# A change to a kernel

A Trainium2 kernel in raw Bass. Each change is traced through the code before it is run; then its result is given, and at the end why.

## The inputs

From the reference program:

~~~python
kernel_name = 'mk_decoder_postln_d2_seqx_r8_508bc6'
~~~

The reference program's inputs, by name, type and shape:

~~~text
x: float32 [8, 128, 256]
ctx_2048: float32 [8, 128, 256]
itok_BxS_0_1023: int32 [8, 128]
mask_BxSxS2_ff0: float32 [8, 128, 128]
L0_attn_Wq: float32 [256, 256]
L0_attn_Wk: float32 [256, 64]
L0_attn_Wv: float32 [256, 64]
L0_attn_Wo: float32 [256, 256]
L0_attn_bo: float32 [256]
L0_xattn_W_kvc: float32 [256, 64]
L0_xattn_W_dq: float32 [256, 96]
L0_xattn_W_uq: float32 [96, 2048]
L0_xattn_W_qr: float32 [96, 1024]
L0_xattn_W_uk: float32 [64, 2048]
L0_xattn_W_kr: float32 [64, 64]
L0_xattn_W_uv: float32 [64, 2048]
L0_xattn_W_o: float32 [2048, 256]
L0_ffn_w_gate: float32 [16, 256]
L0_ffn_wg: float32 [16, 256, 176]
L0_ffn_wu: float32 [16, 256, 176]
L0_ffn_wd: float32 [16, 176, 256]
L0_ffn_sg: float32 [256, 352]
L0_ffn_su: float32 [256, 352]
L0_ffn_sd: float32 [352, 256]
L1_attn_W_qkv: float32 [8192, 256]
L1_attn_W_z: float32 [4096, 256]
L1_attn_W_b: float32 [32, 256]
L1_attn_W_a: float32 [32, 256]
L1_attn_W_out: float32 [256, 4096]
L1_attn_conv_w: float32 [8192, 4]
L1_attn_dt_bias: float32 [32]
L1_attn_A_log: float32 [32]
L1_attn_norm_w: float32 [128]
L1_xattn_wq: float32 [256, 256]
L1_xattn_bq: float32 [256]
L1_xattn_wk: float32 [256, 256]
L1_xattn_bk: float32 [256]
L1_xattn_wv: float32 [256, 256]
L1_xattn_bv: float32 [256]
L1_xattn_wo: float32 [256, 256]
L1_xattn_bo: float32 [256]
L1_ffn_W_gate: float32 [16, 256]
L1_ffn_W_qkv: float32 [768, 256]
~~~

## The kernel

This version passes the check below. Parts that the changes do not touch are left out, as marked.

~~~python
from contextlib import ExitStack
import numpy as np
import concourse.bass as bass
from concourse import mybir
F32 = mybir.dt.float32
BF16 = mybir.dt.bfloat16
I32 = mybir.dt.int32
ALU = mybir.AluOpType
ACT = mybir.ActivationFunctionType
AX = mybir.AxisListType
B, S, D = 8, 128, 256
P = 128
DC = D // P
# ... lines 14 to 18 left out
def at(i, per, n):
    return i * per + n
# ... lines 21 to 34 left out
    def sb(self, name, shape, dt=F32):
        return self.ctx.enter_context(self.nc.sbuf_tensor(f"{self.tag}_{name}", shape, dt))
    def bank(self, name, dt=F32):
# ... lines 38 to 41 left out
def four(ap):
    return ap.rearrange("p (h n) -> p h n", h=4)
# ... lines 44 to 61 left out
    link(pool.affine_select(out=tile, in_=tile, compare_op=ALU.not_equal, fill=1.0, base=0,
                            pattern=[[-1, P]], channel_multiplier=1))
class Attention:
    def __init__(self, ph, name, width, banks, pbuf, ptbuf, stats, out, ident):
        self.width, self.out, self.ident = width, out, ident
        self.S, self.PT, self.O = banks
# ... lines 68 to 77 left out
    def on_tensor(self, pe, i, scores, values):
        w = self.width + 1
        for s in range(QUADS + 2):
            if s < QUADS:
                if s >= 1:
                    pe.wait_ge(self.shifted, at(i, QUADS, s))
                scores(s, self.S).then_inc(self.scores_ready, 1)
# ... lines 85 to 102 left out
    def on_scalar(self, act, i):
        for s in range(QUADS + 1):
            if s >= 1:
# ... lines 106 to 109 left out
                act.activation(self.pt[:, n % 2], four(self.PT[:, :]), ACT.Copy).then_inc(self.pt_copied, 1)
            if s < QUADS:
                act.wait_ge(self.shifted, at(i, QUADS, s + 1))
                act.activation(self.p[:, s % 2], self.p[:, s % 2], ACT.Exp).then_inc(self.exp_ready, 1)
            yield
    def on_vector(self, dve, i):
        w = self.width + 1
        for s in range(QUADS + 2):
            if s < QUADS:
# ... lines 119 to 124 left out
                dve.tensor_tensor(self.p[:, s % 2], four(self.S[:, :]), along(self.stats[:, 4 * s:4 * s + 4], P),
                                  ALU.subtract).then_inc(self.shifted, 1)
# ... lines 127 to 135 left out
class LayerNorm:
# ... lines 137 to 146 left out
    def on_vector(self, dve, i, out, x, y):
        link = Linked(dve, self.step, self.DVE_STEPS, i)
# ... lines 149 to 163 left out
        dve.tensor_scalar(out, self.r[:, :], col(5), self.rstd[:, 2:3], ALU.subtract, ALU.mult).then_inc(self.done, 1)
# ... lines 165 to 168 left out
LAT, QLAT, ROPE, XHD = 64, 96, 64, 128
LOOKBACK = 8
PAIRS = H // 2
class Layer0Lane:
    def __init__(self, nc, ctx, sems, n, ident):
        self.n = n
        ph = Phase(nc, f"a{n}", ctx, sems)
        sb = ph.sb
# ... lines 177 to 202 left out
        self.M, self.S, self.T, self.O = (ph.bank(k) for k in "MSTO")
        self.ln1, self.ln2 = LayerNorm(ph, "ln1"), LayerNorm(ph, "ln2")
        banks = (self.S, self.T, self.O)
# ... lines 206 to 208 left out
        self.x_loaded, self.ctx_loaded, self.x2_stored, self.x2_free = (
            ph.sem(k) for k in "x_loaded ctx_loaded x2_stored x2_free".split())
# ... lines 211 to 222 left out
def layer0_attention(nc, sems, d, x_src, x_dst):
    ctx = ExitStack()
    with ctx:
        ph = Phase(nc, "a", ctx, sems)
        sb, sem = ph.sb, ph.sem
# ... lines 228 to 241 left out
        factors_loaded, weights = sem("factors_loaded"), sem("weights")
        pool_step, consts = sem("pool_step"), sem("consts")
# ... lines 244 to 248 left out
        def _(sp):
            for k in factors:
                sp.dma_start(w[k][:], d[k]).then_inc(factors_loaded, 16)
            for k in shapes:
                if k not in factors:
                    sp.dma_start(w[k][:], d[k]).then_inc(weights, 16)
            for L in lanes:
                sp.dma_start(L.xt[:, :], batch(x_src, L.n)).then_inc(L.x_loaded, 16)
                sp.dma_start(L.ct[:, :], batch(d["ctx"], L.n)).then_inc(L.ctx_loaded, 16)
                sp.sem_inc(L.x2_free, 1)
            for i in range(0, B // LANES - 1):
# ... lines 260 to 262 left out
                for L in lanes:
                    sp.wait_ge(L.ln1.step, at(i, L.ln1.DVE_STEPS, 1))
                    sp.dma_start(L.xt[:, :], batch(x_src, (i + 1) * LANES + L.n)).then_inc(L.x_loaded, 16)
# ... lines 266 to 270 left out
        def _(pool):
# ... lines 272 to 288 left out
            pool.sem_inc(consts, 1)
            pool.wait_ge(weights, 16 * (len(shapes) - len(factors)))
# ... lines 291 to 301 left out
        def _(pe):
            pe.wait_ge(factors_loaded, 16 * len(factors))
            for h in range(H):
                bank, at0 = (lanes[0].M, lanes[1].M)[h // 8], (h % 8) * LAT
# ... lines 306 to 311 left out
            pe.wait_ge(weights, 16 * (len(shapes) - len(factors)))
            pe.wait_ge(consts, 1)
            pe.wait_ge(products_copied, 6)
            def start_batch(i, L):
                pe.wait_ge(L.x_loaded, at(i, 16, 16))
# ... lines 317 to 344 left out
            def lane_program(i, L, more):
# ... lines 346 to 400 left out
                for half, bank in enumerate((L.M, L.S)):
                    for n in range(4):
                        pair = 4 * half + n
# ... lines 404 to 407 left out
                for pair in range(PAIRS):
                    if pair % 4 == 0:
                        pe.wait_ge(L.latT_ready, at(i, 2, pair // 4 + 1))
# ... lines 411 to 420 left out
        def _(act):
            act.wait_ge(products_ready, 1)
            for k, bank in enumerate((lanes[0].M, lanes[1].M)):
                act.activation(wabs[:, 4 * k:4 * k + 4, :], four(bank[0:QLAT, :]), ACT.Copy).then_inc(products_copied, 1)
# ... lines 425 to 427 left out
            def start_batch(i, L):
                act.wait_ge(L.xcT_ps, i + 1)
                act.activation(L.xcT[:, :, :], four(L.M[:, :]), ACT.Copy).then_inc(L.xcT_ready, 1)
# ... lines 431 to 439 left out
            def lane_program(i, L, more):
# ... lines 441 to 461 left out
                for half, bank in enumerate((L.M, L.S)):
                    act.wait_ge(L.latT_ps, at(i, 2, half + 1))
                    act.activation(L.latT[:, 4 * half:4 * half + 4, :], four(bank[:, :]), ACT.Copy).then_inc(L.latT_ready, 1)
# ... lines 465 to 478 left out
        def _(dve):
            dve.wait_ge(weights, 16 * (len(shapes) - len(factors)))
            dve.wait_ge(consts, 1)
# ... lines 482 to 532 left out
def layout_layer0_attention(inp):
# ... lines 534 to 540 left out
    wqk = np.stack([plain, swap]).reshape(2, DC, P, 4, P).transpose(2, 0, 1, 3, 4)
# ... lines 542 to 569 left out
EXPERTS, TOP, INNER = 16, 4, 176
# ... lines 571 to 573 left out
HALF = B // 2
TOKENS = HALF * S
PARTS = 3
def layer0_experts(nc, sems, d, x_src, x_dst):
    ctx = ExitStack()
    with ctx:
        ph = Phase(nc, "b", ctx, sems)
        sb, sem = ph.sb, ph.sem
# ... lines 582 to 586 left out
        before = sb("before", [P, EXPERTS, EXPERTS])
# ... lines 588 to 596 left out
        parts = sb("parts", [P, HALF, P // EXPERTS, EXPERTS], BF16)
        partsT = sb("partsT", [P, TOKENS], BF16)
        zeros = sb("zeros", [P, TOKENS], BF16)
# ... lines 600 to 607 left out
        G, U, R, Y = (G0, G1), (U0, U1), (R0, R1), (Y0, Y1)
# ... lines 609 to 617 left out
        def _(sp):
            sp.dma_start(xt[:, :, :], x_src.rearrange("b p c -> p b c")).then_inc(s["x_loaded"], 16)
            sp.dma_start(wgate[:], d["wgate"]).then_inc(s["weights"], 16)
            for n, loaded in enumerate(group_loaded):
# ... lines 622 to 624 left out
                if n == 0:
                    sp.wait_ge(s["pool_step"], 6)
# ... lines 627 to 629 left out
            for i in range(0, 2):
                sp.wait_ge(s["xo_ready"], at(i, HALF, HALF))
                sp.dma_start(x_dst[bass.ds(i * HALF, HALF)].rearrange("b p c -> p b c"), xo[:, :, :]).then_inc(s["stored"], 16)
# ... lines 633 to 635 left out
        def _(pool):
# ... lines 637 to 649 left out
            pool.sem_inc(s["consts"], 1)
        @block.tensor
        def _(pe):
            pe.wait_ge(s["pool_step"], 2)
            pe.wait_ge(s["x_loaded"], 16)
            for h in range(2):
                for m in range(DC):
# ... lines 657 to 659 left out
                    last.then_inc(s["xT_ps"], 1)
            pe.wait_ge(s["weights"], 16)
# ... lines 662 to 667 left out
            pe.wait_ge(s["consts"], 1)
# ... lines 669 to 710 left out
        def _(act):
            for h in range(2):
                for m in range(DC):
                    act.wait_ge(s["xT_ps"], DC * h + m + 1)
# ... lines 715 to 718 left out
            for i in range(0, 2):
                act.wait_ge(s["route_step"], at(i, ROUTE, 2))
                act.activation(prob[:, 0], prob[:, 0], ACT.Exp).then_inc(s["exp_ready"], 1)
# ... lines 722 to 733 left out
                act.wait_ge(s["ln_step"], at(i, LN, LN - 1))
                act.activation(c[:, 6, :], c[:, 6, :], ACT.Sqrt).then_inc(s["rms_ready"], 1)
        @block.vector
        def _(dve):
            dve.wait_ge(s["consts"], 1)
            dve.wait_ge(s["logits_ready"], 1)
            dve.sem_inc(s["y_free"], 2)
            for i in range(0, 2):
# ... lines 742 to 761 left out
                dve.tensor_copy(parts[:, :, 2, :], route[:, 0]).then_inc(s["route_step"], 1)
# ... lines 763 to 776 left out
                for k in range(2):
                    dve.tensor_tensor(res[:, 2 * k:2 * k + 2, :], xt[:, bass.ds(i * HALF + 2 * k, 2), :],
                                      Y[k][:, :].rearrange("p (b n) -> p b n", b=2), ALU.add).then_inc(s["y_free"], 1)
# ... lines 780 to 802 left out
    return dict(wgate=inp["L0_ffn_w_gate"].T.reshape(DC, P, EXPERTS).transpose(1, 0, 2), wup=wup,
                wdown=down.reshape(ECH, P, D).transpose(1, 0, 2))
KEY_HEADS, VAL_HEADS, DK, TAPS = 16, 32, 128, 4
HB = 4
KB = HB // 2
ROUNDS = VAL_HEADS // HB
AHEAD = 3
ITEMS = HB * B
QK = 2 * KB
CHUNKS = QK + HB
# ... lines 813 to 816 left out
def layer1_delta_rule(nc, sems, d, x_src, x_dst):
    ctx = ExitStack()
    with ctx:
        ph = Phase(nc, "c", ctx, sems)
        sb, sem = ph.sb, ph.sem
        ident = sb("ident", [P, P])
        identb = sb("identb", [P, P], BF16)
        tri = sb("tri", [P, P])
# ... lines 825 to 827 left out
        wba = sb("wba", [P, DC, 2 * VAL_HEADS])
        bias = sb("bias", [P, 2, VAL_HEADS])
        normw = sb("normw", [P, 1])
        wqk = sb("wqk", [P, QK, DC * P])
        wv = sb("wv", [P, HB, DC * P])
        wcqk = sb("wcqk", [P, QK, TAPS])
        wcv = sb("wcv", [P, HB, TAPS])
        wz = sb("wz", [P, DC, HB * P])
        wout = sb("wout", [P, HB, D])
        acc = sb("acc", [P, B, D])
# ... lines 838 to 845 stand in the diff
        sq = sb("sq", [P, 2, B, S])
        root = sb("root", [P, KB, 2, B])
        nrm = sb("nrm", [P, 3, KB, 2, B])
        qinv = sb("qinv", [P, 2, KB, B])
        cj = sb("cj", [P, HB, B])
        V = sb("V", [P, HB, B, S])
        NP = sb("NP", [P, HB, B, 2, S])
        A = sb("A", [P, BL, BL])
        sm = A[:, :, :].rearrange("p a b -> p (a b)").rearrange("p (k b h) -> p k b h", k=4, b=B)
        T = sb("T", [P, BL, BL])
        T0 = sb("T0", [P, BL, BL], BF16)
# ... lines 857 to 862 stand in the diff
        yT = sb("yT", [P, 2, HB, S])
# ... lines 864 to 871 stand in the diff
            var_ready f_step y_scaled yT_ps yT_ready out_ps acc_step
            ln_step ln_log ln_rstd xo_ready stored""".split()
        s = {n: sem(n) for n in names}
        quads = [(h, q) for h in range(HB) for q in range(2)]
        units = [(h, 2 * u) for h in range(HB) for u in range(B // 2)]
        UNITS = len(units)
        flat = lambda ap: ap.rearrange("p a b -> p (a b)")
# ... lines 879 to 884 stand in the diff
            a, b = ((6, 7), (4, 5), (6, 4), (5, 6), (4, 5), (6, 7), (0, 1), (2, 3))[m]
            return banks[a], banks[b]
        def rr(t, h, q):
            return t[:, h, 4 * q:4 * q + 4]
        @block.sync
        def _(sp):
            for dst, k in ((wba, "wba"), (bias, "bias"), (normw, "normw")):
                sp.dma_start(dst[:], d[k]).then_inc(s["weights"], 16)
            sp.dma_start(acc[:, :, :], x_src.rearrange("b p c -> p b c")).then_inc(s["x_loaded"], 16)
            def load(dst, name, r, loaded):
                sp.dma_start(dst[:], d[name][bass.ds(r, 1)].rearrange("a p m n -> (a p) m n")).then_inc(s[loaded], 16)
            def load_qk(r):
                load(wqk, "wqk", r, "qk_loaded")
                load(wcqk, "wcqk", r, "qk_loaded")
            def load_v(r):
                load(wv, "wv", r, "v_loaded")
                load(wcv, "wcv", r, "v_loaded")
            def gather(i):
                for k in range(KB):
                    sp.wait_ge(s["NP_ready"], at(i, ITEMS, (k + 1) * HALF_ITEMS))
                    for r in range(NBL):
                        rows = slice(BL * r, BL * r + BL)
                        sp.dma_start(blocks[0, r, k * HALF_ITEMS:(k + 1) * HALF_ITEMS].rearrange("t j i -> j t i"),
                                     NP[rows, 2 * k:2 * k + 2, :, 0, rows].rearrange("p h b i -> p (h b) i")).then_inc(s["blocks_out"], 16)
                sp.wait_ge(s["blocks_out"], at(i, BLOCKS_OUT, BLOCKS_OUT))
                sp.dma_start(A[:, :, :], blocks[0].rearrange("r t j i -> (r t) j i")).then_inc(s["gathered"], 16)
# ... lines 911 to 916 stand in the diff
                sp.wait_ge(s["T_out"], at(i, 16, 16))
# ... lines 918 to 929 stand in the diff
            load_qk(1)
# ... lines 931 to 936 stand in the diff
                load(wz, "wz", i + 1, "z_loaded")
                sp.wait_ge(s["cv_ready"], at(i + 1, CHUNKS, QK))
                load_qk(i + 2)
                gather(i + 1)
                sp.wait_ge(s["out_ps"], at(i, B, B))
                load(wout, "wout", i + 1, "out_loaded")
            scatter(ROUNDS - 1)
            for b in range(B):
                sp.wait_ge(s["xo_ready"], b + 1)
                sp.dma_start(x_dst[bass.ds(b, 1)].rearrange("a p c -> p a c"), acc[:, bass.ds(b, 1), :]).then_inc(s["stored"], 16)
            sp.wait_ge(s["stored"], 16 * B)
        @block.gpsimd
        def _(pool):
            link = Linked(pool, s["pool_step"])
            fill_identity(pool, link, ident[:, :])
            link(pool.tensor_copy(identb[:, :], ident[:, :]))
            link(pool.memset(tri[:, :], 1.0))
            link(pool.affine_select(out=tri[:, :], in_=tri[:, :], compare_op=ALU.is_ge, fill=0.0, base=0,
# ... lines 955 to 959 left out
            link(pool.memset(T0[:, :, :], 0.0))
            link(pool.affine_select(out=T0[:, :, :], in_=T0[:, :, :], compare_op=ALU.not_equal, fill=1.0, base=0,
                                    pattern=[[1, BL], [-1, BL]], channel_multiplier=0))
# ... lines 963 to 968 stand in the diff
                    pool.wait_ge(s["C_ready"], at(i, 8, n + 1))
                    pool.tensor_tensor(rr(V, h, q), rr(Y, h, q), rr(Y, h, q), ALU.mult).then_inc(s["csq_ready"], 1)
            for i in range(0, ROUNDS):
                round_(i)
        @block.tensor
        def _(pe):
            pe.wait_ge(s["consts"], 1)
            pe.wait_ge(s["x_loaded"], 16)
            for b in range(B):
                bank = banks[b // 2]
# ... lines 979 to 981 left out
                last.then_inc(s["xT_ps"], 1)
            pe.wait_ge(s["weights"], 48)
            pe.wait_ge(s["xT_copied"], 4)
            for b in range(B):
                for c in range(DC):
# ... lines 987 to 993 stand in the diff
                    pe.wait_ge(s["qk_loaded"], at(r, 32, 32))
                if m == QK:
                    pe.wait_ge(s["v_loaded"], at(r, 32, 32))
                    pe.wait_ge(s["E_ready"], at(r, ITEMS, ITEMS))
                if m == QK + 1:
                    pe.wait_ge(s["NP_ready"], at(r, ITEMS, ITEMS))
                if m < 2 and not first:
                    used, per = (("z_ready", B), ("V_ready", 2 * HB))[m]
                    pe.wait_ge(s[used], at(r, per, 0))
                if 2 <= m < QK:
                    pe.wait_ge(s["pad_ready"], at(r, 2 * CHUNKS, 2 * m))
                for q in range(2):
                    for c in range(DC):
                        last = pe.matmul(four(pair[q][:, :]), w[:, c * P:(c + 1) * P], xT[:, c, 4 * q:4 * q + 4, :],
                                         start=c == 0, stop=c == DC - 1)
                last.then_inc(s["proj_ready"], 1)
            def norms(r, m):
                if m == 0:
                    pe.wait_ge(s["pad_ready"], at(r, 2 * CHUNKS, 2))
                pe.wait_ge(s["sq_ready"], at(r, QK, m + 1))
                for b in range(B):
                    last = pe.matmul(banks[7][:, m * B + b:m * B + b + 1], sq[:, m % 2, b, :], ones[:, :], start=True, stop=True)
                last.then_inc(s["norms_ps"], 1)
            def gcrow(i, n):
                h, q = order[n]
# ... lines 1019 to 1030 stand in the diff
                bank = banks[6 + u % 2]
                if u == 0:
                    pe.wait_ge(s["root_ready"], at(i, 1, 1))
                if u >= 2:
# ... lines 1035 to 1039 left out
            def values(i, n):
                pe.wait_ge(s["silu_ready"], at(i, CHUNKS, QK + n + 1))
                if n == 0:
                    pe.wait_ge(s["pad_ready"], at(i, 2 * CHUNKS, 2 * (QK + 1)))
                for q in range(2):
                    if n >= 1:
                        pe.wait_ge(s["V_ready"], at(i, 2 * HB, 2 * n - 1 + q))
# ... lines 1047 to 1049 left out
            def out_gate(i, b):
                if b == 0:
                    pe.wait_ge(s["z_loaded"], at(i, 16, 16))
                    pe.wait_ge(s["pad_ready"], at(i, 2 * CHUNKS, 2 * (QK + 2)))
# ... lines 1054 to 1066 left out
            def items(ps, n, lhsT, rhs):
                h, q = quads[n]
                for b in range(4):
                    last = pe.matmul(banks[n % 4][:, b * P:(b + 1) * P], lhsT(h, 4 * q + b), rhs(h, 4 * q + b), start=True, stop=True)
                last.then_inc(s[ps], 1)
            def apply(i, rep):
                y = V if rep == 0 else Y
                for n in range(8):
                    if rep == 0:
                        pe.wait_ge(s["MT_ready"], at(i, UNITS, min(UNITS - 3 + n, UNITS)))
                    else:
                        pe.wait_ge(s["y_ready"], at(i, 24, 8 * (rep - 1) + n + 1))
                    if n >= 4 or rep:
# ... lines 1080 to 1087 stand in the diff
                for m in range(QK, CHUNKS):
                    project(i, m)
                for b in range(B):
                    out_gate(i, b)
# ... lines 1092 to 1097 left out
                pe.wait_ge(s["pad_ready"], at(i, 2 * CHUNKS, 2 * CHUNKS))
# ... lines 1099 to 1104 left out
                pe.wait_ge(s["V_ready"], at(i, 2 * HB, 2 * HB))
# ... lines 1106 to 1129 left out
                for b in range(B + 1):
                    if b < B:
                        if b >= 2:
                            pe.wait_ge(s["yT_ready"], at(i, B, b - 1))
                        pe.wait_ge(s["y_scaled"], at(i, ITEMS, HB * (b + 1)))
                        for h in range(HB):
                            last = pe.transpose(banks[b % 2][:, h * P:(h + 1) * P], Y[:, h, b, :], ident[:, :])
                        last.then_inc(s["yT_ps"], 1)
                    if b >= 1:
# ... lines 1139 to 1141 left out
                            pe.wait_ge(s["acc_step"], at(i, B, m - 1))
                        for h in range(HB):
                            last = pe.matmul(banks[2 + m % 2][:, 0:D], yT[:, m % 2, h, :], wout[:, h, :], start=h == 0, stop=h == HB - 1)
                        last.then_inc(s["out_ps"], 1)
# ... lines 1146 to 1152 stand in the diff
                norms(0, m)
            for n in range(8):
                decays_and_grams(0, n)
            for i in range(0, ROUNDS - 1):
                round_(i, True)
            round_(ROUNDS - 1, False)
        @block.scalar
        def _(act):
            for n in range(4):
                act.wait_ge(s["xT_ps"], 2 * n + 2)
                act.activation(xT[:, :, 2 * n:2 * n + 2, :], banks[n][:, :].rearrange("p (b c n) -> p c b n", b=2, c=DC), ACT.Copy)\
                    .then_inc(s["xT_copied"], 1)
            ba = banks[4][:, :].rearrange("p (b k h) -> p b k h", b=B, k=2)
            act.wait_ge(s["ba_ps"], 1)
            act.activation(sm[:, 0], ba[:, :, 0, :], ACT.Exp, scale=-1.0).then_inc(s["gate_act"], 1)
            act.wait_ge(s["gate_step"], 2)
            act.activation(sm[:, 2], sm[:, 2], ACT.Exp, scale=-1.0).then_inc(s["gate_act"], 1)
            act.wait_ge(s["gate_step"], 3)
            act.activation(sm[:, 2], sm[:, 3], ACT.Ln).then_inc(s["gate_act"], 1)
            act.wait_ge(s["weights"], 48)
            act.activation(bias[:, 1, :], bias[:, 1, :], ACT.Exp).then_inc(s["gate_act"], 1)
            def copy_in(r, m, first=False):
                act.wait_ge(s["proj_ready"], at(r, CHUNKS, m + 1))
                if m >= 2 or not first:
                    act.wait_ge(s["cv_ready"], at(r, CHUNKS, m - 1))
                    act.wait_ge(s["tap0_ready"], at(r, CHUNKS, m - 1))
                pair = project_banks(m)
# ... lines 1180 to 1183 left out
            def tap0(r, m, first=False):
                act.wait_ge(s["pad_ready"], at(r, 2 * CHUNKS, 2 * m + 2))
                if m < 2 and not first:
                    act.wait_ge(s["vt_ps"], at(r, 2 * HB, 2 * m - 2))
                elif 2 <= m < QK + 2:
                    act.wait_ge(s["silu_ready"], at(r, CHUNKS, m - 1))
                elif m >= QK + 2:
                    act.wait_ge(s["vt_ps"], at(r, 2 * HB, 2 * (m - QK - 1)))
                w = wcqk[:, m, 0:1] if m < QK else wcv[:, m - QK, 0:1]
                act.activation(cv[:, m % 2], pad[:, m % 2, :, 0:S], ACT.Copy, scale=w).then_inc(s["tap0_ready"], 1)
            def silu(r, m, first=False):
                act.wait_ge(s["cv_ready"], at(r, CHUNKS, m + 1))
                dst = qkT[:, m // 2, m % 2] if m < QK else cv[:, m % 2]
                act.activation(dst, cv[:, m % 2], ACT.Silu).then_inc(s["silu_ready"], 1)
                if m < QK:
                    act.wait_ge(s["silu_ready"], at(r, CHUNKS, m + 1))
# ... lines 1200 to 1202 left out
            def take_root(r):
                act.wait_ge(s["norms_ps"], at(r, QK, QK))
                act.activation(root[:, :, :, :].rearrange("p k q b -> p (k q b)"), banks[7][:, 0:QK * B], ACT.Sqrt)\
                    .then_inc(s["root_ready"], 1)
            def out_gate(i, b):
                act.wait_ge(s["z_ps"], at(i, B, b + 1))
                act.activation(zs[:, b, :], banks[6 + b % 2][:, :], ACT.Silu).then_inc(s["z_ready"], 1)
            def copy_quad(i, ps, n, dst, ready):
                act.wait_ge(s[ps], at(i, 8, n + 1))
                act.activation(dst, four(banks[n % 4][:, :]), ACT.Copy).then_inc(s[ready], 1)
# ... lines 1213 to 1221 stand in the diff
                for b in range(B):
                    out_gate(i, b)
                silu(i, QK)
                copy_in(i, QK + 2)
                silu(i, QK + 1)
                copy_in(i, QK + 3)
                for u, (h, b0) in enumerate(units):
# ... lines 1229 to 1241 left out
                for n, (h, q) in enumerate(quads):
# ... lines 1243 to 1245 left out
                    if n % 2:
                        act.wait_ge(s["C_ready"], at(i, 8, n + 1))
                        act.activation(rr(V, h, q), rr(Y, h, q), ACT.Square).then_inc(s["csqa_ready"], 1)
# ... lines 1249 to 1255 left out
                for b in range(B):
# ... lines 1257 to 1259 left out
                    act.activation(yT[:, b % 2], four(banks[b % 2][:, :]), ACT.Copy, scale=normw[:, 0:1]).then_inc(s["yT_ready"], 1)
# ... lines 1261 to 1273 left out
            act.wait_ge(s["ln_step"], 3 * B + 1)
            act.activation(f[:, 1, 0, :], f[:, 0, 0, :], ACT.Ln).then_inc(s["ln_log"], 1)
            act.wait_ge(s["ln_log"], 1)
            act.activation(f[:, 1, 0, :], f[:, 1, 0, :], ACT.Exp, scale=-0.5).then_inc(s["ln_rstd"], 1)
        @block.vector
        def _(dve):
            link = Linked(dve, s["gate_step"])
            ba = banks[4][:, :].rearrange("p (b k h) -> p b k h", b=B, k=2)
            dve.wait_ge(s["weights"], 48)
            dve.wait_ge(s["gate_act"], 1)
            link(dve.tensor_tensor(sm[:, 1], ba[:, :, 1, :], spread(bias[:, 0, :], B), ALU.add))
            link(dve.scalar_tensor_tensor(sm[:, 2], sm[:, 1], -1.0, sm[:, 1], ALU.mult, ALU.max))
            dve.wait_ge(s["gate_act"], 2)
            link(dve.tensor_scalar(sm[:, 3], sm[:, 2], 1.0, None, ALU.add))
            dve.wait_ge(s["gate_act"], 4)
            link(dve.scalar_tensor_tensor(sm[:, 1], sm[:, 1], 0.0, sm[:, 2], ALU.max, ALU.add))
            link(dve.tensor_scalar(sm[:, 0], sm[:, 0], 1.0, None, ALU.add))
# ... lines 1291 to 1297 stand in the diff
                    dve.wait_ge(s["tap0_ready"], at(r, CHUNKS, m + 1))
                else:
                    dve.wait_ge(s["conv_step"], at(r, 2 * CHUNKS, 2 * m + t - 1))
                w = wcqk[:, m, t:t + 1] if m < QK else wcv[:, m - QK, t:t + 1]
                dve.scalar_tensor_tensor(cv[:, m % 2], pad[:, m % 2, :, t:t + S], w, cv[:, m % 2], ALU.mult, ALU.add)\
                    .then_inc(s["conv_step" if t < TAPS - 1 else "cv_ready"], 1)
            def conv(r, m):
                for t in range(1, TAPS):
                    tap(r, m, t)
            def values(i, n, q):
                dve.wait_ge(s["vt_ps"], at(i, 2 * HB, 2 * n + q + 1))
# ... lines 1309 to 1324 stand in the diff
            def decayed(r, n):
                k, q, u = n // 4, n // 2 % 2, n % 2
                dve.wait_ge(s["E_ready"], at(r, ITEMS, 8 * (n // 2) + 8))
                dve.wait_ge(s["GP_ps"], at(r, 8, n + 1))
                for b in range(2):
                    gp = banks[6 + u][:, b * 2 * P:(b + 1) * 2 * P].rearrange("p (a n) -> p a n", a=2)
                    for e in range(2):
                        h, bb = 2 * k + e, 4 * q + 2 * u + b
                        dve.scalar_tensor_tensor(NP[:, h, bb, :, :], spread(NP[:, h, bb, 1, :], 2), cj[:, h, bb:bb + 1], gp,
                                                 ALU.mult, ALU.mult).then_inc(s["NP_ready"], 1)
            def round_(i, more):
# ... lines 1336 to 1352 left out
                for rep in range(3):
                    for n, (h, q) in enumerate(quads):
                        dve.wait_ge(s["apply_ps"], at(i, 24, 8 * rep + n + 1))
                        dve.tensor_tensor(rr(Y, h, q), rr(V, h, q), four(banks[n % 4][:, :]), ALU.subtract).then_inc(s["y_ready"], 1)
# ... lines 1357 to 1379 left out
                def add_out(b):
                    dve.wait_ge(s["out_ps"], at(i, B, b + 1))
                    dve.tensor_tensor(acc[:, b, :], acc[:, b, :], banks[2 + b % 2][:, 0:D], ALU.add).then_inc(s["acc_step"], 1)
# ... lines 1383 to 1401 left out
            for i in range(0, ROUNDS - 1):
                round_(i, True)
            round_(ROUNDS - 1, False)
            dve.wait_ge(s["acc_step"], ROUNDS * B)
            link = Linked(dve, s["ln_step"])
# ... lines 1407 to 1415 stand in the diff
            for b in range(B):
                dve.tensor_scalar(acc[:, b, :], acc[:, b, :], f[:, 2, 0, b:b + 1], f[:, 1, 0, b:b + 1], ALU.subtract, ALU.mult)\
                    .then_inc(s["xo_ready"], 1)
def layout_layer1_delta_rule(inp):
    W = inp["L1_attn_W_qkv"]
    q, k, v = (a.reshape(-1, P, D) for a in np.split(W, [KEY_HEADS * DK, 2 * KEY_HEADS * DK]))
    cw = inp["L1_attn_conv_w"]
    cq, ck, cvv = (a.reshape(-1, P, TAPS) for a in np.split(cw, [KEY_HEADS * DK, 2 * KEY_HEADS * DK]))
    def rounds(k, q, v):
        kq = np.stack([k, q], axis=1).reshape(ROUNDS, QK, *k.shape[1:])
        return np.concatenate([kq, v.reshape(ROUNDS, HB, *v.shape[1:])], axis=1)
    wqkv = rounds(k, q, v).reshape(ROUNDS, CHUNKS, P, DC, P).transpose(0, 4, 1, 3, 2)
    wconv = rounds(ck, cq, cvv).transpose(0, 2, 1, 3)
    wz = inp["L1_attn_W_z"].reshape(ROUNDS, HB * P, DC, P).transpose(0, 3, 2, 1)
    wout = inp["L1_attn_W_out"].T.reshape(ROUNDS, HB, P, D).transpose(0, 2, 1, 3)
# ... lines 1431 to 1437 stand in the diff
    STEPS = 5
    def __init__(self, ph, name, per):
        self.col = ph.sb(name + "_col", [P, 2])
# ... lines 1441 to 1444 left out
    def on_vector(self, dve, i, n, src, out, step_out):
        link = Linked(dve, self.step, self.STEPS * self.per, i)
        link.n = self.STEPS * n
        link(dve.tensor_reduce(self.col[:, 0:1], src, AX.X, ALU.max, apply_absolute_value=True))
# ... lines 1449 to 1452 left out
        dve.tensor_scalar(out, self.t[:, 1, :], MAGIC, None, ALU.subtract).then_inc(self.done, 1)
        dve.wait_ge(self.done, at(i, self.per, n + 1))
class Layer1Lane:
    def __init__(self, nc, ctx, sems, n, ident):
        self.n = n
        ph = Phase(nc, f"d{n}", ctx, sems)
        sb = ph.sb
# ... lines 1460 to 1488 left out
        self.M, self.S, self.T, self.O = (ph.bank(k) for k in "MSTO")
# ... lines 1490 to 1492 left out
        banks = (self.S, self.T, self.O)
        self.cross_att = Attention(ph, "cross", HD, banks, self.pbuf, self.ptbuf, self.stats, self.osb, ident)
        self.self_att = Attention(ph, "self", HD, banks, self.pbuf, self.ptbuf, self.stats, self.osb2, ident)
        self.x_loaded, self.ctx_loaded, self.mask_loaded, self.stored = (
            ph.sem(k) for k in "x_loaded ctx_loaded mask_loaded stored".split())
# ... lines 1498 to 1511 left out
def layer1_attention(nc, sems, d, x_src, x_dst):
    ctx = ExitStack()
    with ctx:
        ph = Phase(nc, "d", ctx, sems)
        sb, sem = ph.sb, ph.sem
# ... lines 1517 to 1530 left out
        s = {n: sem(n) for n in "weights pool_step consts w8T_ps w8T_ready wstep_ps wstep_ready".split()}
# ... lines 1532 to 1536 left out
        def _(sp):
            for k in shapes:
                sp.dma_start(w[k][:], d[k]).then_inc(s["weights"], 16)
            for L in lanes:
                sp.dma_start(L.ct[:, :], batch(d["ctx"], L.n)).then_inc(L.ctx_loaded, 16)
                sp.dma_start(L.xt[:, :], batch(x_src, L.n)).then_inc(L.x_loaded, 16)
                sp.dma_start(L.mask[:, :], batch(d["mask"], L.n)).then_inc(L.mask_loaded, 16)
                sp.sem_inc(L.xo_free, 1)
            for i in range(0, B // LANES - 1):
# ... lines 1546 to 1551 left out
                for L in lanes:
                    sp.wait_ge(L.ln1.step, at(i, L.ln1.DVE_STEPS, 1))
                    sp.dma_start(L.xt[:, :], batch(x_src, (i + 1) * LANES + L.n)).then_inc(L.x_loaded, 16)
# ... lines 1555 to 1559 left out
        def _(pool):
# ... lines 1561 to 1577 left out
            pool.sem_inc(s["consts"], 1)
            pool.wait_ge(s["weights"], 16 * len(shapes))
# ... lines 1580 to 1595 left out
        def _(pe):
            pe.wait_ge(s["weights"], 16 * len(shapes))
            pe.wait_ge(s["consts"], 1)
# ... lines 1599 to 1694 left out
        def _(act):
# ... lines 1696 to 1699 left out
            act.activation(wstep_row[:, :, :], lanes[0].S[:, :].rearrange("p (k n) -> p k n", k=2), ACT.Copy).then_inc(s["wstep_ready"], 1)
# ... lines 1701 to 1715 left out
            def lane_program(i, L, more):
# ... lines 1717 to 1726 left out
                act.activation(L.prob[:, 0, :], L.prob[:, 0, :], ACT.Exp).then_inc(L.exp_ready, 1)
# ... lines 1728 to 1749 left out
        def _(dve):
            dve.wait_ge(s["weights"], 16 * len(shapes))
            dve.wait_ge(s["consts"], 1)
# ... lines 1753 to 1763 left out
            def quantize_input(i, L):
                dve.wait_ge(L.x_loaded, at(i, 16, 16))
                L.xquant.on_vector(dve, i, 0, L.xt[:, :], L.x8[:, 0, :], L.xstep[:, 0:1])
            def start_batch(i, L):
                dve.wait_ge(L.kv_ps, i + 1)
                for c in range(DC):
                    dve.tensor_scalar(L.kT[:, c, :], L.S[:, c * P:(c + 1) * P], w["bk"][:, c:c + 1], None, ALU.add).then_inc(L.kT_ready, 1)
# ... lines 1771 to 1826 left out
def layout_layer1_attention(inp):
    by_chunk = lambda a: a.reshape(DC, P, -1).transpose(1, 0, 2)
    bqo = np.broadcast_to(np.stack([inp["L1_xattn_bq"], inp["L1_xattn_bo"]])[None], (P, 2, D))
    return dict(ctx=inp["ctx_2048"], mask=inp["mask_BxSxS2_ff0"], wq8=by_chunk(inp["L1_xattn_wq"]), wo8=by_chunk(inp["L1_xattn_wo"]),
                wk=by_chunk(inp["L1_xattn_wk"].T), wv=by_chunk(inp["L1_xattn_wv"].T), bk=inp["L1_xattn_bk"].reshape(DC, P).T,
                bv=np.broadcast_to(inp["L1_xattn_bv"].reshape(1, D), (P, D)), bqo=bqo, wtop=by_chunk(inp["L1_ffn_W_gate"].T),
                wqkv=by_chunk(inp["L1_ffn_W_qkv"].T))
PHASES = (("a", layout_layer0_attention, layer0_attention), ("b", layout_layer0_experts, layer0_experts),
          ("c", layout_layer1_delta_rule, layer1_delta_rule), ("d", layout_layer1_attention, layer1_attention))
def decoder(nc, x, weights, out):
    src = x
    for n, (tag, _, build) in enumerate(PHASES):
        last = n == len(PHASES) - 1
        dst = out if last else nc.dram_tensor(f"x_after_{tag}", (B, S, D), F32, kind="Internal").ap()
        sems = []
        build(nc, sems, weights[tag], src, dst)
# ... lines 1843 to 1846 left out
        src = dst
def kernel(**inputs):
# ... lines 1849 to 1854 left out
    weights = {}
    for tag, layout, _ in PHASES:
        weights[tag] = {}
        for name, a in layout(inputs).items():
            full = f"{tag}_in_{name}"
            arrays[full] = np.ascontiguousarray(a)
            weights[tag][name] = nc.dram_tensor(full, a.shape, mybir.dt.from_np(a.dtype), kind="ExternalInput").ap()
# ... lines 1862 to 1864 left out
~~~

## The check

Each version is built for the chip and then run in the instruction-level simulator with its race detector on. The run must end, and the outputs must be finite and agree with the reference within bounds. A version can fail by a data race, a semaphore race, a deadlock, NaN or inf, wrong values, a read of memory that it has not written, or a refusal by the build. The simulator fills memory that was never written with NaN and refuses most reads of bytes that still belong to an earlier tile.

## Change 1, to the kernel above

~~~diff
--- before.py
+++ after.py
@@ -838,8 +838,11 @@
         xT = sb("xT", [P, DC, B, P])
         beta = sb("beta", [P, B, VAL_HEADS])
         g = sb("g", [P, B, VAL_HEADS])
-        gcn = sb("gcn", [P, B, VAL_HEADS])
-        gR, gcnR, betaR = (sb(n, [P, HB, B]) for n in ("gR", "gcnR", "betaR"))
+        betaR = sb("betaR", [P, HB, B])
+        pair = sb("pair", [P, 2])
+        gparts = sb("gparts", [P, 2, 2, 3, S], BF16)
+        row_side = sb("row_side", [P, 2, 4 * S], BF16)
+        col_side = sb("col_side", [P, 2, 8, S], BF16)
         pad = sb("pad", [P, 2, B, TAPS - 1 + S])
         cv = sb("cv", [P, 2, B, S])
         qkT = sb("qkT", [P, KB, 2, B, S])
@@ -857,6 +860,8 @@
         tmp = sb("tmp", [P, 256])
         Tb = sb("Tb", [P, ITEMS, P])
         Y = sb("Y", [P, HB, B, S])
+        row_base = Y[:, 0].rearrange("p b n -> p (b n)")[:, 0:4 * S]
+        col_base = Y[:, 1]
         zs = sb("zs", [P, B, HB * P])
         s2 = sb("s2", [P, HB, B])
         f = sb("f", [P, 3, HB, B])
@@ -864,8 +869,9 @@
         banks = [ph.bank(f"bank{n}") for n in range(8)]
         HALF_ITEMS = ITEMS // KB
         blocks = nc.dram_tensor("diagonal_blocks", (2, NBL, ITEMS, BL, BL), F32, kind="Internal").ap()
+        parts = nc.dram_tensor("decay_parts", (2, 2, VAL_HEADS, 4, 3, S), BF16, kind="Internal").ap()
         no_blocks = nc.dram_tensor("no_blocks", (BL, ITEMS, BL), F32, kind="Internal").ap()
-        names = """none_stored blocks_out T_out weights consts pool_step x_loaded xT_ps xT_copied ba_ps gate_step gate_act gc_ps gates_ready
+        names = """none_stored bases_loaded bases_ready parts_stored even_rows_loaded odd_rows_loaded blocks_out T_out weights consts pool_step x_loaded xT_ps xT_copied ba_ps gate_step gate_act gc_ps gates_ready
             qk_loaded v_loaded z_loaded out_loaded gates_used proj_ready pad_ready tap0_ready conv_step cv_ready silu_ready sq_ready norms_ps
             root_ready rms_ready csqa_ready norm_step gcrow_ps E_ready GP_ps NP_ready gathered elim_step Tb_placed diag_cleared
             vt_ps V_ready z_ps z_ready MT_ps MT_ready apply_ps y_ready C_ps C_ready csq_ready s2_ready
@@ -879,6 +885,8 @@
         ELIM = 2 * (BL - 1) + 1
         BLOCKS_OUT = 16 * KB * NBL
         F_STEPS = 2 * KB + 2
+        SIDE = 16
+        rows_loaded = s["even_rows_loaded"], s["odd_rows_loaded"]
         order = [(2 * k + e, q) for k in range(KB) for q in range(2) for e in range(2)]
         block = ctx.enter_context(nc.Block())
         def project_banks(m):
@@ -911,6 +919,15 @@
                 for r in range(NBL):
                     rows = slice(BL * r, BL * r + BL)
                     sp.dma_start(NP[rows, :, :, 0, rows].rearrange("p h b i -> p (h b) i"), no_blocks).then_inc(s["diag_cleared"], 16)
+            def load_rows(r):
+                if r >= 2:
+                    sp.wait_ge(s["gcrow_ps"], at(r - 2, 8, 8))
+                for n, (h, q) in enumerate(order):
+                    at0, head = SIDE * n, r * HB + h
+                    sp.dma_start(row_side[at0:at0 + 3, r % 2, :].rearrange("p (b t) -> p b t", b=4),
+                                 parts[0, q, head].rearrange("b p t -> p b t")).then_inc(rows_loaded[r % 2], 16)
+                    sp.dma_start(col_side[at0 + 3:at0 + 15, r % 2, n, :], parts[1, q, head].rearrange("b p t -> (b p) t"))\
+                        .then_inc(rows_loaded[r % 2], 16)
             def scatter(i):
                 sp.wait_ge(s["elim_step"], at(i, ELIM, ELIM))
                 sp.dma_start(blocks[1].rearrange("r t i j -> (r t) i j"), T[:, :, :]).then_inc(s["T_out"], 16)
@@ -918,12 +935,23 @@
                 for r in range(NBL):
                     rows = slice(BL * r, BL * r + BL)
                     sp.dma_start(Tb[rows, :, rows], blocks[1, r].rearrange("t i j -> i t j")).then_inc(s["Tb_placed"], 16)
+            sp.dma_start(row_base, d["row_side"]).then_inc(s["bases_loaded"], 16)
+            sp.dma_start(col_base, d["col_side"]).then_inc(s["bases_loaded"], 16)
             load_qk(0)
             load_v(0)
             load(wz, "wz", 0, "z_loaded")
             load(wout, "wout", 0, "out_loaded")
             sp.wait_ge(s["consts"], 1)
             sp.dma_start(no_blocks, Tb[0:BL, :, 0:BL]).then_inc(s["none_stored"], 16)
+            for k in range(2):
+                sp.wait_ge(s["gate_step"], 12 + k)
+                for b in range(4):
+                    sp.dma_start(parts[k, :, :, b].rearrange("q h p t -> h q p t"), gparts[VAL_HEADS * b:VAL_HEADS * b + VAL_HEADS, k])\
+                        .then_inc(s["parts_stored"], 16)
+            sp.wait_ge(s["bases_ready"], 4)
+            sp.wait_ge(s["parts_stored"], 128)
+            load_rows(0)
+            load_rows(1)
             sp.wait_ge(s["none_stored"], 16)
             sp.wait_ge(s["proj_ready"], QK)
             sp.wait_ge(s["cv_ready"], QK)
@@ -931,6 +959,8 @@
             gather(0)
             for i in range(ROUNDS - 1):
                 scatter(i)
+                if 2 <= i + 1 < ROUNDS:
+                    load_rows(i + 1)
                 sp.wait_ge(s["cv_ready"], at(i, CHUNKS, CHUNKS))
                 load_v(i + 1)
                 sp.wait_ge(s["z_ps"], at(i, B, B))
@@ -963,6 +993,10 @@
             link(pool.memset(Tb[:, :, :], 0.0))
             link(pool.memset(pad[:, :, :, :], 0.0))
             pool.memset(ones[:, :], 1.0).then_inc(s["consts"], 1)
+            pool.wait_ge(s["bases_loaded"], 32)
+            for k in range(2):
+                pool.tensor_copy(row_side[:, k, :], row_base).then_inc(s["bases_ready"], 1)
+                pool.tensor_copy(col_side[:, k, :, :], col_base).then_inc(s["bases_ready"], 1)
             def round_(i):
                 for n in range(0, 8, 2):
                     h, q = quads[n]
@@ -987,7 +1021,9 @@
                     last = pe.matmul(banks[4][:, 64 * b:64 * b + 64], xT[:, c, b, :], wba[:, c, :], start=c == 0, stop=c == DC - 1)
             last.then_inc(s["ba_ps"], 1)
             pe.wait_ge(s["gate_step"], 6)
-            pe.matmul(banks[5][:, 0:B * VAL_HEADS], tri[:, :], flat(g[:, :, :]), start=True, stop=True).then_inc(s["gc_ps"], 1)
+            for q in range(2):
+                last = pe.matmul(banks[3][:, q * S:(q + 1) * S], flat(g[:, 4 * q:4 * q + 4, :]), tri[:, :], start=True, stop=True)
+            last.then_inc(s["gc_ps"], 1)
             def project(r, m, first=False):
                 pair, w = project_banks(m), wqk[:, m] if m < QK else wv[:, m - QK]
                 if m == 0:
@@ -1019,12 +1055,11 @@
                 bank = banks[4 + n % 2]
                 if n == 0:
                     pe.wait_ge(s["pad_ready"], at(i, 2 * CHUNKS, 2 * QK))
+                    pe.wait_ge(rows_loaded[i % 2], at(i // 2, 256, 256))
                 if n >= 2:
                     pe.wait_ge(s["E_ready"], at(i, ITEMS, 4 * (n - 1)))
                 pe.matmul(four(bank[:, :]), identb[:, :], spread(hiddenb[:, :], 4), start=True, stop=False)
-                for b in range(4):
-                    last = pe.matmul(bank[:, b * P:(b + 1) * P], gR[:, h, 4 * q + b:4 * q + b + 1].broadcast_to([P, P]), tri[:, :],
-                                     start=False, stop=b == 3)
+                last = pe.matmul(bank[:, :], col_side[:, i % 2, n, :], row_side[:, i % 2, :], start=False, stop=True)
                 last.then_inc(s["gcrow_ps"], 1)
             def gram(i, u):
                 k, b0 = u // 4, 2 * (u % 4)
@@ -1080,8 +1115,6 @@
                         pe.wait_ge(s["y_ready"], at(i, 24, 8 * rep + n - 3))
                     items("apply_ps", n, lambda h, b: NP[:, h, b, 0, :], lambda h, b: y[:, h, b, :])
             def decays_and_grams(r, n):
-                if n == 0:
-                    pe.wait_ge(s["gates_used"], at(r, 3, 3))
                 gcrow(r, n)
                 gram(r, n)
             def round_(i, more):
@@ -1146,7 +1179,7 @@
                     if more and b + AHEAD + 2 < 8:
                         decays_and_grams(i + 1, b + AHEAD + 2)
                 pe.wait_ge(s["acc_step"], at(i, B, B))
-            pe.wait_ge(s["gate_step"], 8)
+            pe.wait_ge(s["gate_step"], 7)
             for m in range(QK):
                 project(0, m, first=True)
             for m in range(QK):
@@ -1213,9 +1246,7 @@
             def decays(r, n):
                 h, q = order[n]
                 act.wait_ge(s["gcrow_ps"], at(r, 8, n + 1))
-                for b in range(4):
-                    act.activation(NP[:, h, 4 * q + b, 1, :], banks[4 + n % 2][:, b * P:(b + 1) * P], ACT.Exp,
-                                   bias=gcnR[:, h, 4 * q + b:4 * q + b + 1]).then_inc(s["E_ready"], 1)
+                act.activation(NP[:, h, 4 * q:4 * q + 4, 1, :], four(banks[4 + n % 2][:, :]), ACT.Exp).then_inc(s["E_ready"], 4)
             def round_(i, more):
                 copy_in(i, QK)
                 copy_in(i, QK + 1)
@@ -1291,7 +1322,14 @@
             link(dve.scalar_tensor_tensor(g[:, :, :], sm[:, 1], -1.0, spread(bias[:, 1, :], B), ALU.mult, ALU.mult))
             link(dve.reciprocal(beta[:, :, :], sm[:, 0]))
             dve.wait_ge(s["gc_ps"], 1)
-            link(dve.tensor_scalar(flat(gcn[:, :, :]), banks[5][:, 0:B * VAL_HEADS], -1.0, None, ALU.mult))
+            gc = banks[3][:, 0:2 * S].rearrange("p (q t) -> p q t", q=2)
+            rest = tmp[:, 0:2 * S].rearrange("p (q t) -> p q t", q=2)
+            link(dve.tensor_copy(gparts[:, 0, :, 0, :], gc))
+            link(dve.tensor_tensor(rest, gc, gparts[:, 0, :, 0, :], ALU.subtract))
+            link(dve.tensor_copy(gparts[:, 0, :, 1, :], rest))
+            link(dve.tensor_tensor(rest, rest, gparts[:, 0, :, 1, :], ALU.subtract))
+            link(dve.tensor_copy(gparts[:, 0, :, 2, :], rest))
+            link(dve.tensor_scalar(gparts[:, 1], gparts[:, 0], -1.0, None, ALU.mult))
             dve.wait_ge(s["consts"], 1)
             def tap(r, m, t):
                 if t == 1:
@@ -1309,16 +1347,14 @@
                 dve.tensor_tensor(rr(V, n, q), four(banks[4 + q][:, :]), along(nrm[:, 0, n // 2, 0, 4 * q:4 * q + 4], P), ALU.mult)\
                     .then_inc(s["V_ready"], 1)
             def gates(r):
-                for dst, src in ((gR, g), (gcnR, gcn), (betaR, beta)):
-                    dve.tensor_copy(dst[:, :, :], src[:, :, bass.ds(r * HB, HB)].rearrange("p b h -> p h b"))\
-                        .then_inc(s["gates_used"], 1)
+                dve.tensor_copy(betaR[:, :, :], beta[:, :, bass.ds(r * HB, HB)].rearrange("p b h -> p h b")).then_inc(s["gates_used"], 1)
             def factors(r):
                 link = Linked(dve, s["norm_step"], 3 + KB, r)
                 dve.wait_ge(s["root_ready"], at(r, 1, 1))
                 link(dve.tensor_scalar(nrm[:, 0], root[:, :, :, :], TINY, None, ALU.max))
                 link(dve.reciprocal(nrm[:, 1], nrm[:, 0]))
                 link(dve.tensor_tensor(nrm[:, 2], nrm[:, 1], nrm[:, 1], ALU.mult))
-                dve.wait_ge(s["gates_used"], at(r, 3, 3))
+                dve.wait_ge(s["gates_used"], r + 1)
                 for k in range(KB):
                     link(dve.tensor_tensor(cj[:, 2 * k:2 * k + 2, :], betaR[:, 2 * k:2 * k + 2, :], spread(nrm[:, 2, k, 0, :], 2), ALU.mult))
                 link.close()
@@ -1407,9 +1443,9 @@
             for b in range(B):
                 dve.bn_stats(cj[:, 0, 0:6], acc[:, b, :]).then_inc(s["ln_step"], 1)
                 dve.wait_ge(s["ln_step"], 3 * b + 1)
-                dve.bn_aggr(gR[:, 0, 0:2], cj[:, 0, 0:6]).then_inc(s["ln_step"], 1)
+                dve.bn_aggr(pair[:, :], cj[:, 0, 0:6]).then_inc(s["ln_step"], 1)
                 dve.wait_ge(s["ln_step"], 3 * b + 2)
-                dve.tensor_copy(f[:, 2, 0:2, b], gR[:, 0, 0:2]).then_inc(s["ln_step"], 1)
+                dve.tensor_copy(f[:, 2, 0:2, b], pair[:, :]).then_inc(s["ln_step"], 1)
                 dve.wait_ge(s["ln_step"], 3 * b + 3)
             dve.tensor_scalar(f[:, 0, 0, :], f[:, 2, 1, :], LN_EPS, None, ALU.add).then_inc(s["ln_step"], 1)
             dve.wait_ge(s["ln_rstd"], 1)
@@ -1431,7 +1467,12 @@
     wba = np.concatenate([inp["L1_attn_W_b"], inp["L1_attn_W_a"]]).T.reshape(DC, P, 2 * VAL_HEADS).transpose(1, 0, 2)
     bias = np.broadcast_to(np.stack([inp["L1_attn_dt_bias"], inp["L1_attn_A_log"]])[None], (P, 2, VAL_HEADS))
     wqk, wcqk = (np.concatenate([a, a[:1]]) for a in (wqkv.reshape(ROUNDS, P, CHUNKS, DC * P)[:, :, :QK], wconv[:, :, :QK]))
-    return dict(wqk=wqk, wcqk=wcqk, wv=wqkv.reshape(ROUNDS, P, CHUNKS, DC * P)[:, :, QK:], wcv=wconv[:, :, QK:], wz=wz, wout=wout, wba=wba, bias=bias, normw=inp["L1_attn_norm_w"].reshape(P, 1))
+    row_side, col_side = np.zeros((8, 16, 4, S), np.float32), np.zeros((8, 16, 8, S), np.float32)
+    for n in range(8):
+        col_side[n, 0:3, n] = 1.0
+        for b in range(4):
+            row_side[n, 3 + 3 * b:6 + 3 * b, b] = 1.0
+    return dict(row_side=row_side.reshape(P, 4 * S), col_side=col_side.reshape(P, 8, S), wqk=wqk, wcqk=wcqk, wv=wqkv.reshape(ROUNDS, P, CHUNKS, DC * P)[:, :, QK:], wcv=wconv[:, :, QK:], wz=wz, wout=wout, wba=wba, bias=bias, normw=inp["L1_attn_norm_w"].reshape(P, 1))
 LEVELS, QUANT_EPS = 127.0, 1e-8
 MAGIC = 1.5 * 2.0 ** 23
 class Quantizer:
~~~

### Trace

1. The hunks, in order.
   - Buffers: gcn, gR and gcnR go. betaR stays, and pair, gparts, row_side and col_side come.
   - row_base and col_base alias Y[:,0] and Y[:,1]. DRAM parts and five semaphores are new, as are SIDE = 16 and rows_loaded.
   - SP: load_rows, base loads, stores of gparts, load_rows(0), (1) and (i+1).
   - Pool: four copies of the bases into row_side and col_side.
   - PE: the cumulative sum moves from banks[5] to banks[3]. gcrow uses one bf16 matmul instead of four. The gates_used wait is dropped, and the gate_step wait goes from 8 to 7.
   - ACT: one Exp with an increment of 4.
   - DVE: a three-part split, a shorter gates, and pair in the final norm.
   - Layout: row_side and col_side arrays.

2. gate_step counts. Links in printed order: sm1 is 1, sm2 is 2, sm3 is 3, sm1 is 4, sm0 is 5, g is 6, reciprocal is 7. The new ones: copy 8, subtract 9, copy 10, subtract 11, copy 12, negate 13. SP waits `12 + k`: at 12 all three parts of gparts[:,0] exist, and at 13 gparts[:,1] exists. PE waits 6 before reading g, which is exact.

3. Is banks[3] free for the cumulative sum? It held transposes for b = 6, 7, and PE has passed `xT_copied` 4, so ACT has read it. The two matmuls write columns 0–127 and 128–255 with start=True. The second clears has_written bits, not data, as the Trainium skill's PSUM page states, and neither accumulates later. DVE reads the bank at steps 8 and 9.
   The opening projections use pairs (6,7), (4,5), (6,4), (5,6), never 3. The first later printed writer is project(0, 7), behind project(0, 5), which waits NP_ready 32. That follows steps 8 and 9 on DVE through the links. No collision.

4. Does lowering the PE wait to 7 expose a bank? banks[4] held ba, read by ACT (gate_act 1) and by DVE link 1. Both precede step 7. banks[5] no longer holds gc. Closed.

5. Mathematics of the sum: lhsT is g[:, 4q:4q+4, :] flattened to 128 columns b*32+h, and rhs is tri. Output row b*32+h, column t, is gc at t for batch 4q+b. Formerly gR broadcast against tri gave the same gc_t along the columns.

6. Storing the parts. For each b the source is gparts[32b:32b+32, k], shape [32,2,3,128]. The destination parts[k,:,:,b] is (2,32,3,128), rearranged to h q p t. Shapes and meanings match. Eight DMAs of 16 give 128, the value waited on, so no partial count can pass.

7. load_rows, n = 0, 3, 7. Partitions start at 0, 48, 112. Row target [3,4,128] from parts[0,q,head] turned to p b t. Column target partitions at0+3 to at0+14, 12 rows, from (b p) t, 12 rows. The largest is 112+15 = 127, inside 128. Sixteen DMAs of 16 give 256 per load. PE waits `at(i // 2, 256, 256)`: round 0 waits even 256, round 1 odd 256, round 2 even 512, round 7 odd 1024.
   Could round 2's increments mix with round 0's? load_rows(2) waits gcrow_ps 8, which follows the full 256. Closed, and the same wait protects the slot against overwriting.

8. The product for n = 3: contraction rows 48–50 have ones in col_side[..,3] and gc_t in row_side, giving gc_t for every b. Rows 51+3b to 53+3b have -gc_j in col_side and 1 only in batch b, giving -gc_j. Row 63 is zero on both sides. Other blocks have col_side zero at n = 3, because the base is zero there and DMA writes only its own n. The sum is gc_t - gc_j plus hiddenb, what bias gcnR formerly completed. Three bf16 pieces hold about 24 bits and products with 1 are exact, so accuracy holds.

9. Is every byte of row_side and col_side written? Pool copies whole slots k = 0 and 1 from the bases, [P,512] and [P,8,128], after bases_loaded 32, and SP waits bases_ready 4 before overwriting. The base arrays are fp32 as Y is, and Pool casts between SBUF tensors, touching no PSUM.
   Can Y be overwritten before Pool reads it? DVE writes Y only after apply, which depends on rows and so on bases_ready. Closed.

10. Removed wait on gates_used in PE: what else did it order? It stood before gR reads, now gone. gcrow overwrites banks 4 and 5, last holding this round's projections and the previous round's values. At n = 0 it waits pad_ready 2*QK, and project m = 1 waited V_ready for the whole previous round, so those reads are covered. ACT's NP slot 1 writes follow gcrow_ps, after PE's earlier reads in program order. betaR is ordered by `gates_used`, r + 1, matching one increment a round.

11. E_ready: eight Exps of 4 give 32 = ITEMS. PE waits 4*(n-1): n = 2 waits 4, n = 7 waits 24. DVE waits 8, 16, 24, 32. All are multiples of 4, so each wait is met at a whole instruction.
   Is an increment of 4 legal? The Trainium skill's overview says compute semaphores go by 1; it shows no refusal of a larger one. That remains the residual doubt. The Exp output [P,4,128] with step 256 equals the four former rows.

12. DVE split operands: gc is the only PSUM input, [P,2,128]. rest uses all 256 columns of tmp, and links separate the steps. The outputs are SBUF, legal in bf16. pair replaces gR[:,0,0:2] with [P,2], and the assignments of pair inside project and copy_in are local to those functions.

13. Deadlock: SP now waits gate_step 13 before load_rows(0), having already issued weights, x, qk and v. Pool's copies need only bases_loaded. In the loop, load_rows(i+1) waits gcrow_ps of round i-1, finished before elimination of round i. No cycle.

14. Space: printed buffers sum to about 202 KB with net growth of about 8 KB: 3072 + 2048 + 4096 + 8 less 1280. Left-out constants are small, and about 208 KiB (212,992 bytes) is usable. It fits with several KiB to spare.

15. Weighing: the riskiest new access is the reuse of row_side and col_side slots by DMA, closed by `sp.wait_ge(s["gcrow_ps"], at(r - 2, 8, 8))`. No fault was found. The increment of 4 and left-out lines leave some doubt. The forecast is a pass.

Verdict before the run: it passes the check (chance of passing: 84 in 100).

### Result

The version passed the check. It also gave the right result on a Trainium2 chip.

## Why change 1 passed

A near version failed with a semaphore race:

~~~text
SemaphoreRace: PE (I-5818) waits for semaphore $104 c_rows_loaded >= 256, which can be met by SP (I-5206) (incremented it to 16), SP (I-5207) (incremented it to 32), SP (I-5208) (incremented it to 48), SP (I-5209) (incremented it to 64), SP (I-5210) (incremented it to 80), SP (I-5211) (incremented it to 96), SP (I-5212) (incremented it to 112), SP (I-5213) (incremented it to 128), SP (I-5214) (incremented it to 144), SP (I-5215) (incremented it to 160), SP (I-5216) (incremented it to 176), SP (I-5217) (incremented it to 192), SP (I-5218) (incremented it to 208), SP (I-5219) (incremented it to 224), SP (I-5220) (incremented it to 240), SP (I-5221) (incremented it to 256) and also by SP (I-522 [cut]
~~~

From that version to this one:

~~~diff
--- before.py
+++ after.py
@@ -872,5 +872,5 @@
         parts = nc.dram_tensor("decay_parts", (2, 2, VAL_HEADS, 4, 3, S), BF16, kind="Internal").ap()
         no_blocks = nc.dram_tensor("no_blocks", (BL, ITEMS, BL), F32, kind="Internal").ap()
-        names = """none_stored bases_loaded bases_ready parts_stored rows_loaded blocks_out T_out weights consts pool_step x_loaded xT_ps xT_copied ba_ps gate_step gate_act gc_ps gates_ready
+        names = """none_stored bases_loaded bases_ready parts_stored even_rows_loaded odd_rows_loaded blocks_out T_out weights consts pool_step x_loaded xT_ps xT_copied ba_ps gate_step gate_act gc_ps gates_ready
             qk_loaded v_loaded z_loaded out_loaded gates_used proj_ready pad_ready tap0_ready conv_step cv_ready silu_ready sq_ready norms_ps
             root_ready rms_ready csqa_ready norm_step gcrow_ps E_ready GP_ps NP_ready gathered elim_step Tb_placed diag_cleared
@@ -887,4 +887,5 @@
         F_STEPS = 2 * KB + 2
         SIDE = 16
+        rows_loaded = s["even_rows_loaded"], s["odd_rows_loaded"]
         order = [(2 * k + e, q) for k in range(KB) for q in range(2) for e in range(2)]
         block = ctx.enter_context(nc.Block())
@@ -925,7 +926,7 @@
                     at0, head = SIDE * n, r * HB + h
                     sp.dma_start(row_side[at0:at0 + 3, r % 2, :].rearrange("p (b t) -> p b t", b=4),
-                                 parts[0, q, head].rearrange("b p t -> p b t")).then_inc(s["rows_loaded"], 16)
+                                 parts[0, q, head].rearrange("b p t -> p b t")).then_inc(rows_loaded[r % 2], 16)
                     sp.dma_start(col_side[at0 + 3:at0 + 15, r % 2, n, :], parts[1, q, head].rearrange("b p t -> (b p) t"))\
-                        .then_inc(s["rows_loaded"], 16)
+                        .then_inc(rows_loaded[r % 2], 16)
             def scatter(i):
                 sp.wait_ge(s["elim_step"], at(i, ELIM, ELIM))
@@ -1055,5 +1056,5 @@
                 if n == 0:
                     pe.wait_ge(s["pad_ready"], at(i, 2 * CHUNKS, 2 * QK))
-                    pe.wait_ge(s["rows_loaded"], at(i, 256, 256))
+                    pe.wait_ge(rows_loaded[i % 2], at(i // 2, 256, 256))
                 if n >= 2:
                     pe.wait_ge(s["E_ready"], at(i, ITEMS, 4 * (n - 1)))
~~~

The place most open to a break is the pair `load_rows(0)` and `load_rows(1)`. For `r < 2` nothing separates them, so 32 DMAs can be in flight. Each load issues 2 × 8 DMAs of 16, or 256.

The near version put both loads on `s["rows_loaded"]`. Its message says the PE wait for `c_rows_loaded >= 256` can be met by SP increments I-5206 to I-5221 and also by a further SP increment, whose id is cut; that is likely the first DMA of `load_rows(1)`. A total of 256 did not prove that the first load had landed. The DMA page of the Trainium skill gives the rule: two DMAs in flight on one semaphore can fill each other's count, so each in-flight slot needs its own.

Here `.then_inc(rows_loaded[r % 2], 16)` and `pe.wait_ge(rows_loaded[i % 2], at(i // 2, 256, 256))` give each buffer slot its own semaphore. The next load on the even one, `load_rows(2)`, first waits for `gcrow_ps` at 8. PE reaches 8 only after passing its wait for 256, so later increments cannot meet the earlier wait. `load_rows(3)` waits for 16 in the same way. This version passed the simulator and gave the right result on a chip.

The trace in hindsight. The forecast was right. Step 7 decided it: it counted 256 per load, followed the even and odd semaphores to 256, 512 and 1024, and closed the reuse by round 2 with the `gcrow_ps` wait. It did not put the overlap of rounds 0 and 1 as a question, although its separate counts cover it.

Step 7 has one false figure: "The largest is 112+15 = 127". The column slice ends before `at0 + 15`, so the largest partition written is 112 + 14 = 126.

The open doubt of step 11, an increment of 4 by one Exp, is settled by the build and the chip result. Step 14 assumed that the left-out constants are small; the successful build shows that the space suffices.

To carry over. When loads for two buffer slots are issued back to back and the consumer waits for each load separately, check that each slot has its own semaphore, and that the next load on that semaphore is issued only after the consumer has passed its wait for the previous one, or after all the increments that this wait counts.
